# A change to a kernel

A Trainium2 kernel in raw Bass. Each change is traced through the code before it is run; then its result is given, and at the end why.

## The inputs

From the reference program:

~~~python
kernel_name = 'mk_adaln_attn_ffn_d2_seqx_r8_00ec2e'
~~~

The reference program's inputs, by name, type and shape:

~~~text
x: float32 [4, 256, 256]
fside_BxSxS_0: float32 [4, 256, 256]
cond_512: float32 [4, 64]
L0_cond_w: float32 [256]
L0_cond_u: float32 [256]
L0_attn_Wq: float32 [256, 256]
L0_attn_bq: float32 [256]
L0_attn_Wk: float32 [256, 256]
L0_attn_bk: float32 [256]
L0_attn_Wv: float32 [256, 256]
L0_attn_bv: float32 [256]
L0_attn_Wo: float32 [256, 256]
L0_attn_bo: float32 [256]
L0_cond2_w: float32 [256]
L0_cond2_u: float32 [256]
L0_ffn_W1: float32 [1024, 256]
L0_ffn_b1: float32 [1024]
L0_ffn_W2: float32 [256, 1024]
L0_ffn_b2: float32 [256]
L1_cond_w: float32 [256]
L1_cond_u: float32 [256]
L1_attn_Wq: float32 [256, 256]
L1_attn_Wk: float32 [256, 256]
L1_attn_Wv: float32 [256, 256]
L1_attn_Wb: float32 [256, 16]
L1_attn_bb: float32 [16]
L1_attn_Wo: float32 [256, 256]
L1_cond2_w: float32 [256]
L1_cond2_u: float32 [256]
L1_ffn_wg: float32 [256, 8]
L1_ffn_fc1_w: float32 [8, 256, 1024]
L1_ffn_fc1_b: float32 [8, 1024]
L1_ffn_fc2_w: float32 [8, 1024, 256]
L1_ffn_fc2_b: float32 [8, 256]
~~~

## The kernel

This version passes the check below. Parts that the changes do not touch are left out, as marked.

~~~python
from contextlib import ExitStack
import numpy as np
import concourse.bass as bass
from concourse import mybir
F32 = mybir.dt.float32
BF16 = mybir.dt.bfloat16
I32 = mybir.dt.int32
ALU = mybir.AluOpType
ACT = mybir.ActivationFunctionType
AX = mybir.AxisListType
P = 128
B, T, D = 4, 256, 256
N = B * T
CT = D // P
H = 16
HD = D // H
HALF = HD // 2
QT = T // P
VW = HD + 1
NV = 3
GH = 4
NG = H // GH
HID = 1024
MT = HID // P
E = 8
CAP = 2 * N // E
TD = 64
NT = N // P
BLK = 32
NB = P // BLK
PAIRS_Q = (0, 0, 1, 1, 0, 2)
PAIRS_K = (0, 1, 0, 1, 2, 0)
SROWS = len(PAIRS_Q) * HD
MROWS = SROWS + 2
MASKED = -1e30
NO_KEY = 1e20
TWO_BF16_ONES = float(np.array([0x3F803F80], np.uint32).view(np.float32)[0])
EXP30 = float(np.exp(np.float32(30.0)))
ROUND = 12582912.0
QMAX = 7.0
THRESHOLD = 0.05
SCORE_SCALE = 1.0 / HD ** 0.5
RINGS = {
# ... lines 44 to 54 left out
}
def interleave(first, second):
    o = []
    for i in range(max(len(first), len(second))):
        o += first[i:i + 1] + second[i:i + 1]
    return o
def make_order():
    def groups(kind, layer, b):
        return [(kind, layer, b, j) for j in range(NG)]
    o = [("wkv", 0, 0), ("wkv", 0, 1), ("weigh", 0, 0), ("gate", 0, 0), ("proj", 0, 0), ("weigh", 0, 1), ("gate", 0, 1),
         ("proj", 0, 1), ("wkv", 0, 2)] + groups("scores", 0, 0) + [("max", 0, 0), ("weigh", 0, 2)]
    for b in range(B):
        if b + 2 < B:
            o += [("gate", 0, b + 2), ("proj", 0, b + 2)]
        o += [("probs", 0, b, 0), ("probs", 0, b, 1)]
        if b + 1 < B:
            o.append(("scores", 0, b + 1, 0))
        o += [("probs", 0, b, 2), ("probs", 0, b, 3)]
        if b + 1 < B:
            o += [("scores", 0, b + 1, j) for j in range(1, NG)] + [("max", 0, b + 1)]
        o += [("pv", 0, b), ("wkv", 1, b)]
        if b == 0:
            o += [("wkv", 0, 3), ("otr", 0, b), ("weigh", 1, 0), ("oT", 0, b), ("wo", 0, b), ("gate", 1, b),
                  ("weigh", 0, 3), ("wkv", 2, b), ("largest", 0), ("largest", 1), ("weigh", 2, b)]
# ... lines 79 to 90 left out
                                                                                 ("gate", 2, 1)]
    o += groups("kscores", 1, 0) + [("kmax", 1, 0), ("proj", 1, 1), ("beta", 1)]
    o += groups("kprobs", 1, 0) + [("den", 0), ("blocks", 0)]
    for b in range(B):
        ahead = []
        if b + 1 < B:
            ahead += groups("kscores", 1, b + 1) + [("kmax", 1, b + 1)]
        ahead += groups("scores", 1, b) + [("max", 1, b)]
        if b + 1 < B:
            ahead += groups("kprobs", 1, b + 1)
        late = groups("probs", 1, b)
        invert = [("den", b + 1), ("blocks", b + 1)] if b + 1 < B else []
        solve = [("inverse", b)]
        for s in range(QT * NB):
            if s:
                solve.append(("gather", b, s))
            solve.append(("solve", b, s))
        if b == 0:
            o += ahead + late + interleave(solve, invert)
            late = []
        elif b + 1 == B:
            o += interleave(solve, ahead + late)
            late = []
        else:
            o += interleave(solve, ahead + invert)
        if b + 2 < B:
            o += [("gate", 2, b + 2), ("proj", 1, b + 2), ("beta", b + 2)]
        o += late + [("pv", 1, b), ("otr", 1, b), ("oT", 1, b), ("wo", 1, b), ("gate", 3, b)]
    o += [("route",)] + [("ytok", i) for i in range(B)] + [("rank",)] + [("xtok", i) for i in range(B)]
    o += [("dispT", 0), ("up", 0, 0), ("dispT", 1), ("up", 0, 1)]
    for e in range(E):
# ... lines 122 to 130 left out
ORDER = make_order()
# ... lines 132 to 135 left out
    for step in ORDER:
        use = RINGS.get(step[0])
# ... lines 138 to 141 left out
        slot = n % 2
# ... lines 143 to 147 left out
USE = count_rings()
NUMBER = {}
for _step in ORDER:
    NUMBER[_step] = sum(1 for s in NUMBER if s[0] == _step[0])
CONSTS = {"ident": P, "tri": P, "ones": P, "cos": T, "sin": CT * T, "masks": 4 * P, "rev": E,
          "trash": 2 * NT}
CONST_W = sum(CONSTS.values())
CONST_AT = {}
# ... lines 156 to 159 left out
COLS = {"w": 4 * CT, "u": 4 * CT, "bq": CT, "bk": CT, "bo": CT, "b1": MT, "b2": CT, "fb1": E * MT}
COL_W = sum(COLS.values())
COL_AT = {}
# ... lines 163 to 166 left out
def program(nc, d):
    with ExitStack() as ctx:
        def sem(name):
            return ctx.enter_context(nc.semaphore(name))
        words = (nc.sbuf_usable_end - nc.sbuf_base) // 4 - 16
        arena = ctx.enter_context(nc.sbuf_tensor("arena", [P, words], F32))
        psum = ctx.enter_context(nc.psum_tensor("psum", [P, 8, 512], F32))
        top = [0]
        def take(n, at=None):
            if at is None:
                at, top[0] = top[0], top[0] + n
                assert top[0] <= words, (top[0], words)
            return arena[:, at:at + n]
        def v3(ap, a):
            return ap.rearrange("p (a b) -> p a b", a=a)
# ... lines 182 to 188 left out
        QK, KQ, QK_STRICT, KQ_STRICT = range(4)
# ... lines 190 to 193 left out
        small = take(80)
        xT = v3(take(CT * N), CT)
        G = [v3(take(CT * N), CT) for _ in range(2)]
        wq, wk, wv, wo = (v3(take(CT * D), CT) for _ in range(4))
# ... lines 198 to 214 left out
        uaug = uflat[:, 0:QT * H * VW].rearrange("p (t h e) -> p t h e", t=QT, h=H)
        prob = take(H * (T + P)).rearrange("p (h t) -> p h t", h=H)
        otok = v3(take(QT * D), QT)
        oT = v3(take(CT * T), CT)
# ... lines 219 to 230 left out
        kprob = [take(H * (T + P)).rearrange("p (h t) -> p h t", h=H) for _ in range(2)]
# ... lines 232 to 234 left out
        invT = [take(BLK * BLK) for _ in range(2)]
        cT = take(BLK)
        beta = [take(QT * H) for _ in range(2)]
        cc = [take(QT * H) for _ in range(2)]
        nbias = take(QT * H)
        zz, zt = (c_["masks"][:, i * D:(i + 1) * D] for i in range(2))
        top[0] = max(top[0], e_end)
        def oraw(layer, b):
            return oraw0 if layer == 0 else kprob[b % 2][:, 0:4, 0:T].rearrange("p h t -> p h t")
        top_all = top[0]
        top[0] = r1
        fcw = [(v3(take(CT * HID), CT), v3(take(MT * D), MT)) for _ in range(2)]
        hE = [v3(take(MT * CAP), MT) for _ in range(2)]
        b2b = v3(take(E * D), E)
        ytok = v3(take(NT * D), NT)
        xtok = v3(take(NT * D), NT)
        dtok = [v3(take(2 * D), 2) for _ in range(2)]
        dT = [v3(take(CT * CAP), CT) for _ in range(2)]
        eo = [v3(take(2 * D), 2) for _ in range(2)]
        got = [v3(take(NT * D), NT) for _ in range(2)]
        outt = v3(take(NT * D), NT)
        rt = take(24 * NT * E)
        idx = take(4 * NT).bitcast(I32)
        zero = take(D)
        assert top[0] <= words, (top[0], words)
        top[0] = max(top[0], top_all)
        rows_order = [s for s in ORDER if s[0] in ("max", "kmax")]
        tern_flat = take(CT * HID, at=r1 + 4 * (H * T // 2))
        oraw0 = take(QT * H * 32, at=r1 + 5 * (H * T // 2))
        def tern_tmp(i):
            return v3(tern_flat, (CT, MT)[i])
        def x_count(g, b):
            return (g - 1) * B + b + 1
        def stack_count(name, layer, b):
            n = b // 2 + 1
            if layer and name != "kq":
                n += B // 2
            return 16 * len(PAIRS_Q) * CT * n
        def row_count(name, layer, b):
            n = b // 2 + 1
            if layer and name == "q":
                n += B // 2
            return 16 * 2 * QT * n
        R = {}
        rt_at = [0]
        def ra(n):
            rt_at[0] += n
            return rt[:, rt_at[0] - n:rt_at[0]]
# ... lines 283 to 292 left out
        def big(slot, bank):
            return psum[:, 3 * slot + bank, :]
        def wide(slot):
            return psum[:, 3 * slot:3 * slot + 2, :]
        def single(slot):
            return psum[:, 6 + slot, :]
        loaded = {k: sem(f"loaded_{k}") for k in
                  ("const", "cond", "fs", "x", "att0", "tern", "att1")}
        written = {"big": sem("big_psum_written"), "small": sem("small_psum_written")}
# ... lines 302 to 307 left out
        ek_ready = sem("ek_ready")
        euk_ready = sem("euk_ready")
        euk_used = sem("euk_used")
        scanned = sem("recurrences_ready")
        summed = sem("sums_ready")
        oraw_ready = sem("attended_raw")
        nbias_ready = sem("minus_max_ready")
# ... lines 315 to 341 left out
        blocks_ready = sem("blocks_ready")
        inv_ready = sem("inverses_ready")
        invT_ready = sem("inverses_T_ready")
        z_ready = sem("rhs_ready")
        u_ready = sem("solved_ready")
        coef_ready = sem("coefficients_ready")
        zeroed = sem("zero_rows_ready")
        disp_zero = sem("dispatch_zeroed")
        ytok_ready, xtok_ready = sem("ytok_ready"), sem("xtok_ready")
        logits_exp_in, logits_exp = sem("logits_in"), sem("logits_exp")
        choice_ready = sem("choice_ready")
        rt_ready = sem("indices_ready")
        scattered = sem("scattered")
        w_loaded = [sem(f"expert_weights_{i}") for i in range(2)]
        b2_loaded = sem("expert_bias_loaded")
        dtok_loaded = [sem(f"dispatched_{i}") for i in range(2)]
        dT_ready = sem("dispatched_T")
# ... lines 359 to 365 left out
        def bt(b):
            return slice(b * T, (b + 1) * T)
        def n_before(step, kind=None):
            return NUMBER[step]
        @block.sync
        def _(sp):
            sp.dma_start(cond, d["cond"].rearrange("(o b) t -> o b t", o=1).to_broadcast([P, B, TD])).then_inc(loaded["cond"], 16)
            sp.dma_start(cols, d["columns"]).then_inc(loaded["const"], 16)
            sp.dma_start(fsT, d["fsT"]).then_inc(loaded["fs"], 16)
            sp.dma_start(const, d["consts"]).then_inc(loaded["const"], 16)
            sp.dma_start(xT, d["xT"]).then_inc(loaded["x"], 16)
            for w_, n_ in ((wq, "wq0"), (wk, "wk0"), (wv, "wv0"), (wo, "wo0")):
                sp.dma_start(w_, d[n_]).then_inc(loaded["att0"], 16)
            sp.dma_start(bvb, d["bv"].rearrange("(o c) -> o c", o=1).to_broadcast([P, D])).then_inc(loaded["att0"], 16)
            sp.dma_start(bbb, d["bb"].rearrange("(o c) -> o c", o=1).to_broadcast([P, H])).then_inc(loaded["att0"], 16)
            sp.dma_start(wb, d["wb"]).then_inc(loaded["att0"], 16)
            sp.dma_start(w1, d["w1T"]).then_inc(loaded["tern"], 16)
            sp.dma_start(w2, d["w2T"]).then_inc(loaded["tern"], 16)
            n_stack = {k: 0 for k in stacked}
            n_rows = 0
            experts_loaded = 0
            def load_expert(e):
                if e >= 2:
                    sp.wait_ge(written["big"], USE["down", e - 2][2] + 1)
                sp.dma_start(fcw[e % 2][0], d["fc1"][e]).then_inc(w_loaded[e % 2], 16)
                sp.dma_start(fcw[e % 2][1], d["fc2"][e]).then_inc(w_loaded[e % 2], 16)
            def load_dispatched(e):
                if e >= 2:
                    sp.wait_ge(written["big"], USE["dispT", e - 2][2] + 1)
                sp.dma_start(dtok[e % 2], d["disp"][e * CAP:(e + 1) * CAP, :].rearrange("(s p) c -> p s c", p=P)
                             ).then_inc(dtok_loaded[e % 2], 16)
            for step in ORDER:
                kind = step[0]
                if kind == "proj":
# ... lines 400 to 417 left out
                    for name, _, _ in names:
                        sp.wait_ge(stacked[name, par], n_stack[name, par])
                    sp.nop().then_inc(parts_used, 1)
                elif kind in ("max", "kmax"):
                    _, layer, b = step
# ... lines 423 to 425 left out
                    for pt in range(2):
                        for t in range(QT):
                            r = (pt * QT + t) * H
                            sp.dma_start(stack[name, b % 2][SROWS + pt:SROWS + pt + 1, :, t * P:(t + 1) * P],
                                         src[r:r + H, :]).then_inc(mrows[name, b % 2], 16)
                elif kind == "route":
                    sp.wait_ge(gated, NUMBER["gate", 3, B - 1] + 1)
                    load_expert(0)
                    load_expert(1)
                    sp.dma_start(b2b, d["fb2"].rearrange("(o e) c -> o e c", o=1).to_broadcast([P, E, D])).then_inc(b2_loaded, 16)
                    sp.wait_ge(zeroed, 1)
                    sp.dma_start(d["disp"][0:E * CAP, :].rearrange("(p a) c -> p a c", p=P),
                                 zero[:, :].unsqueeze(1).to_broadcast([P, E * CAP // P, D])).then_inc(disp_zero, 16)
                elif kind == "dispT":
                    if step[1] == 0:
                        sp.wait_ge(scattered, 16 * 2 * NT)
                        load_dispatched(0)
                        load_dispatched(1)
                elif kind == "down":
                    e = step[1]
                    if e + 2 < E:
                        load_dispatched(e + 2)
                        load_expert(e + 2)
                    sp.wait_ge(eo_ready, e + 1)
                    sp.dma_start(d["eo"][e * CAP:(e + 1) * CAP, :].rearrange("(s p) c -> p s c", p=P), eo[e % 2]
                                 ).then_inc(eo_stored[e % 2], 16)
# ... lines 452 to 457 left out
        def _(pe):
            def acquire(step):
                ring, slot, n, before = USE[step]
                for e in ("act", "dve"):
                    if before[e]:
                        pe.wait_ge(freed[ring, slot, e], before[e])
                return slot
            def mm(out, lhsT, rhs, start=True, stop=True):
                return nc.tensor.matmul(out, lhsT, rhs, start=start, stop=stop)
            def wrote(step, ins):
                ins.then_inc(written[USE[step][0]], 1)
            count = {}
            for step in ORDER:
# ... lines 471 to 552 left out
                elif kind == "pv":
# ... lines 554 to 558 left out
                    else:
                        pe.wait_ge(u_ready, QT * NB * (b + 1))
                        val = uflat
                    slot = acquire(step)
# ... lines 563 to 568 left out
                elif kind == "otr":
                    _, layer, b = step
                    pe.wait_ge(oraw_ready, layer * B + b + 1)
                    slot = acquire(step)
                    raw = oraw0.rearrange("p (g t) -> p g t", g=4) if layer == 0 else oraw(1, b)
                    for t in range(QT):
                        for g in range(4):
                            last = nc.tensor.transpose(wide(slot)[:, t, g * P:(g + 1) * P], raw[:, g, t * P:(t + 1) * P],
                                                       ident)
                    wrote(step, last)
                elif kind == "oT":
                    _, layer, b = step
                    pe.wait_ge(o_ready, layer * B + b + 1)
                    slot = acquire(step)
                    out = v3(big(slot, 0), CT)
# ... lines 584 to 608 left out
                elif kind == "fc2":
                    _, h, c = step
                    pe.wait_ge(hid_ready, MT * (h + 1))
                    slot = acquire(step)
                    for m in range(MT):
                        last = mm(big(slot, 0), w2[:, m, c * P:(c + 1) * P], hid[:, m, h * 512:(h + 1) * 512],
                                  m == 0, m == MT - 1)
                    wrote(step, last)
                elif kind == "gather":
                    _, b, s = step
                    t, r = divmod(s, NB)
                    pe.wait_ge(u_ready, QT * NB * b + s)
                    slot = acquire(step)
                    kp, u = kprob[b % 2], uaug
                    rows = slice(r * BLK, (r + 1) * BLK)
                    for h in range(H):
                        out = single(slot)[rows, h * HD:(h + 1) * HD]
                        if t == 0:
                            last = mm(out, kp[0:r * BLK, h, rows], u[0:r * BLK, 0, h, 0:HD])
                        else:
                            last = mm(out, kp[:, h, P + r * BLK:P + (r + 1) * BLK], u[:, 0, h, 0:HD], True, r == 0)
                            if r:
                                last = mm(out, kp[0:r * BLK, h, T + r * BLK:T + (r + 1) * BLK],
                                          u[0:r * BLK, 1, h, 0:HD], False, True)
                    wrote(step, last)
                elif kind == "solve":
                    _, b, s = step
                    t, r = divmod(s, NB)
                    if s == 0:
                        pe.wait_ge(invT_ready, b + 1)
                        pe.wait_ge(kprobs_ready, NG * (b + 1))
                    pe.wait_ge(z_ready, QT * NB * b + s + 1)
                    slot = acquire(step)
                    rows = slice(r * BLK, (r + 1) * BLK)
# ... lines 643 to 675 left out
                elif kind == "dispT":
                    e = step[1]
                    pe.wait_ge(dtok_loaded[e % 2], 16 * (e // 2 + 1))
                    slot = acquire(step)
                    out = v3(big(slot, 0), CT)
# ... lines 681 to 685 left out
                elif kind == "up":
                    _, e, half = step
                    if half == 0:
                        pe.wait_ge(dT_ready, e + 1)
                        pe.wait_ge(w_loaded[e % 2], 32 * (e // 2 + 1))
                    slot = acquire(step)
                    out = wide(slot).rearrange("p a (m t) -> p (a m) t", m=2)
                    for mm_ in range(MT // 2):
                        m = half * (MT // 2) + mm_
                        for ci in range(CT):
                            last = mm(out[:, mm_, :], fcw[e % 2][0][:, ci, m * P:(m + 1) * P], dT[e % 2][:, ci, :],
                                      ci == 0, ci == CT - 1)
                    wrote(step, last)
                elif kind == "down":
                    e = step[1]
                    pe.wait_ge(hE_ready, 2 * e + 2)
                    slot = acquire(step)
                    out = v3(big(slot, 0), 2)
                    for s in range(2):
                        for m in range(MT):
                            last = mm(out[:, s, :], hE[e % 2][:, m, s * P:(s + 1) * P], fcw[e % 2][1][:, m, :],
                                      m == 0, m == MT - 1)
                    wrote(step, last)
        @block.scalar
        def _(act):
            own = [0]
            def step_(ins):
                own[0] += 1
                ins.then_inc(act_own, 1)
            def settle():
                act.wait_ge(act_own, own[0])
            def filled(step):
                ring, slot, n, before = USE[step]
                act.wait_ge(written[ring], n + 1)
                return slot
            def give_back(step, ins):
                ring, slot, n, before = USE[step]
                ins.then_inc(freed[ring, slot, "act"], 1)
            A = nc.scalar.activation
# ... lines 725 to 732 left out
            for step in ORDER:
# ... lines 734 to 790 left out
                elif kind in ("probs", "kprobs"):
# ... lines 792 to 794 left out
                    if kind == "probs":
                        dst = prob
                        if b or layer:
                            pl, pb = (layer, b - 1) if b else (0, B - 1)
                            act.wait_ge(written["big"], USE["pv", pl, pb][2] + 1)
                    else:
                        dst = kprob[b % 2]
                        if b >= 2:
                            act.wait_ge(written["small"], USE["gather", b - 2, QT * NB - 1][2] + 1)
                            act.wait_ge(written["big"], USE["otr", 1, b - 2][2] + 1)
                        elif b == 0 and j == 0:
                            act.wait_ge(gate_ready, NUMBER["weigh", 3, B - 1] + 1)
                            act.wait_ge(written["big"], USE["fc2", 1, CT - 1][2] + 1)
                    hs = slice(j * GH, (j + 1) * GH)
                    step_(A(dst[:, hs, 0:T], wide(slot).rearrange("p a (h t) -> p (a h) t", h=2), ACT.Exp,
# ... lines 810 to 813 left out
                    act.wait_ge(freed[ring, sl, "act"], before["act"] + 1)
                    act.nop().then_inc(probs_ready if kind == "probs" else kprobs_ready, 1)
                elif kind == "kscores":
                    _, layer, b, j = step
                    slot = filled(step)
                    act.wait_ge(nbias_ready, NUMBER[step] + 1)
                    if j == 0 and b >= 2:
                        act.wait_ge(z_ready, QT * NB * (b - 1))
                    for t in range(QT):
                        for jj in range(GH):
                            h = j * GH + jj
# ... lines 825 to 827 left out
                                s_ = wide(slot)[:, jj // 2, (jj % 2) * T:(jj % 2 + 1) * T]
                            n = t * H + h
                            ins = A(s_, s_, ACT.Exp, bias=nbias[:, n:n + 1], scale=SCORE_SCALE,
                                    accum_out=cc[b % 2][:, n:n + 1])
                            if t == QT - 1 and jj == GH - 1:
                                give_back(step, ins)
                elif kind == "pv":
# ... lines 835 to 837 left out
                    if layer == 0:
                        if b:
                            act.wait_ge(written["big"], USE["otr", 0, b - 1][2] + 1)
                        dst = oraw0.rearrange("p (a c) -> p a c", a=2)
                        src = wide(slot)
                    else:
                        act.wait_ge(written["small"], USE["gather", b, QT * NB - 1][2] + 1)
                        act.wait_ge(blocks_ready, b + 1)
                        dst = oraw(1, b)
                        src = wide(slot).rearrange("p a (g t) -> p (a g) t", g=2)
                    give_back(step, A(dst, src, ACT.Copy))
                    ring, sl, nn, before = USE[step]
                    act.wait_ge(freed[ring, sl, "act"], before["act"] + 1)
                    act.nop().then_inc(oraw_ready, 1)
                elif kind == "oT":
                    slot = filled(step)
                    n = NUMBER[step]
                    if n:
                        prev = [s for s in ORDER if s[0] == "wo"][n - 1]
                        act.wait_ge(written["big"], USE[prev][2] + 1)
                    give_back(step, A(oT, v3(big(slot, 0), CT), ACT.Copy))
                    ring, sl, nn, before = USE[step]
                    act.wait_ge(freed[ring, sl, "act"], before["act"] + 1)
                    act.nop().then_inc(oT_ready, 1)
                elif kind == "ternary":
                    i = step[1]
# ... lines 864 to 913 left out
        def _(dve):
            V = nc.vector
            own = [0]
            def st(ins):
                own[0] += 1
                ins.then_inc(dve_own, 1)
            def settle():
                dve.wait_ge(dve_own, own[0])
            def link(ins):
                st(ins)
                settle()
            def filled(step):
                ring, slot, n, before = USE[step]
                dve.wait_ge(written[ring], n + 1)
                return slot
            def give_back(step, ins):
                ring, slot, n, before = USE[step]
                ins.then_inc(freed[ring, slot, "dve"], 1)
            def after_give_back(step):
                ring, slot, n, before = USE[step]
                dve.wait_ge(freed[ring, slot, "dve"], before["dve"] + 1)
# ... lines 935 to 956 left out
            for step in ORDER:
# ... lines 958 to 1173 left out
                elif kind == "den":
                    b = step[1]
                    ring, sl, nn, before = USE["kscores", 1, b, NG - 1]
                    dve.wait_ge(freed[ring, sl, "act"], before["act"] + 1)
                    link(V.tensor_scalar_max(cc[b % 2], cc[b % 2], 1e-20))
                    link(V.reciprocal(cT, cc[b % 2]))
                    link(V.tensor_tensor(cc[b % 2], cT, beta[b % 2], ALU.mult))
                elif kind == "blocks":
                    b = step[1]
                    if b:
                        dve.wait_ge(inv_ready, b)
                    if b >= 2:
                        dve.wait_ge(written["small"], USE["solve", b - 2, QT * NB - 1][2] + 1)
                    blk_src = invT[b % 2]
                    ring, sl, nn, before = USE["kprobs", 1, b, NG - 1]
                    dve.wait_ge(freed[ring, sl, "act"], before["act"] + 1)
                    st(V.transpose(cT, cc[b % 2]))
                    kp = kprob[b % 2]
                    for r in range(NB):
                        rows = slice(r * BLK, (r + 1) * BLK)
# ... lines 1194 to 1198 left out
                    V.transpose(blkA.rearrange("p (i j) -> p i j", i=BLK),
                                blk_src.rearrange("p (n i) -> p i n", i=BLK)).then_inc(blocks_ready, 1)
                    dve.wait_ge(blocks_ready, b + 1)
                elif kind == "inverse":
                    b = step[1]
                    dve.wait_ge(inv_ready, b + 1)
                    if b >= 2:
                        dve.wait_ge(written["small"], USE["solve", b - 2, QT * NB - 1][2] + 1)
                    V.transpose(invT[b % 2].rearrange("p (n i) -> p i n", i=BLK),
                                blkX.rearrange("p (i j) -> p i j", i=BLK)).then_inc(invT_ready, 1)
                    dve.wait_ge(invT_ready, b + 1)
                    ring, sl, nn, before = USE["proj", 1, b]
                    dve.wait_ge(freed[ring, sl, "act"], before["act"] + 1)
                    rows = slice(0, BLK)
                    V.tensor_copy(v3(zz[rows, :], H), vaug[b % NV][rows, 0, :, 0:HD]).then_inc(z_ready, 1)
                elif kind == "gather":
                    _, b, s = step
                    t, r = divmod(s, NB)
                    rows = slice(r * BLK, (r + 1) * BLK)
                    slot = filled(step)
                    cb = cc[b % 2][rows, t * H:(t + 1) * H].unsqueeze(2).to_broadcast([BLK, H, HD])
                    give_back(step, V.tensor_tensor(v3(zt[rows, :], H), v3(single(slot)[rows, 0:H * HD], H), cb,
                                                    ALU.mult))
                    after_give_back(step)
                    V.tensor_tensor(v3(zz[rows, :], H), vaug[b % NV][rows, t, :, 0:HD], v3(zt[rows, :], H),
                                    ALU.subtract).then_inc(z_ready, 1)
                elif kind == "solve":
                    _, b, s = step
# ... lines 1227 to 1229 left out
                    if s == 0 and b:
                        dve.wait_ge(written["big"], USE["pv", 1, b - 1][2] + 1)
                    give_back(step, V.tensor_copy(uaug[rows, t, :, 0:HD], v3(single(slot)[rows, 0:H * HD], H)))
                    after_give_back(step)
                    V.nop().then_inc(u_ready, 1)
                elif kind == "route":
                    slot = filled(step)
                    lg = v3(single(slot)[:, 0:NT * E], NT)
                    def e8(ap):
                        return ap.unsqueeze(2).to_broadcast([P, NT, E])
                    def r3(k):
                        return v3(R[k], NT)
                    st(V.memset(zero, 0.0))
                    settle()
                    V.nop().then_inc(zeroed, 1)
                    link(V.reduce_max(R["mx"], lg, AX.X))
                    give_back(step, V.tensor_tensor(r3("logit"), lg, e8(R["mx"]), ALU.subtract))
                    after_give_back(step)
                    V.nop().then_inc(logits_exp_in, 1)
                    dve.wait_ge(logits_exp, 1)
                    link(V.reduce_sum(R["sum"], r3("exp"), AX.X))
# ... lines 1251 to 1268 left out
                        st(V.tensor_tensor(R["gate"][s], R["m"][s], R["tmp"][1], ALU.mult))
# ... lines 1270 to 1295 left out
                        link(V.tensor_tensor(R["slot"][s], R["base"][s], R["tmp"][0], ALU.add))
# ... lines 1297 to 1304 left out
                        link(V.tensor_tensor(R["gate"][s], R["gate"][s], R["valid"][s], ALU.mult))
# ... lines 1306 to 1333 left out
                    link(V.scalar_tensor_tensor(out=outt[:, t, :], in0=got[0][:, t, :], scalar=R["gate"][0][:, t:t + 1],
                                                in1=xtok[:, t, :], op0=ALU.mult, op1=ALU.add))
                    V.scalar_tensor_tensor(out=outt[:, t, :], in0=got[1][:, t, :], scalar=R["gate"][1][:, t:t + 1],
                                           in1=outt[:, t, :], op0=ALU.mult, op1=ALU.add).then_inc(out_ready, 1)
        @block.gpsimd
        def _(pool):
            own = [0]
            def link(ins):
                own[0] += 1
                ins.then_inc(pool_own, 1)
                pool.wait_ge(pool_own, own[0])
            RED = bass.bass_isa.ReduceOp
            G_ = nc.gpsimd
            def ones_rows(layer):
                for par in range(2):
                    two = stack["k", par][SROWS:MROWS, :, :].rearrange("p h t -> p (h t)").bitcast(F32)
                    G_.memset(two, TWO_BF16_ONES).then_inc(ones_ready, 1)
                    pool.wait_ge(ones_ready, 2 * layer + par + 1)
            ones_rows(0)
            for step in ORDER:
                kind = step[0]
                if kind == "wkv":
                    _, c, b = step
                    n = NUMBER[step]
                    scan, gk = scans[n % 2], gks[n % 2]
                    pool.wait_ge(scanned, n + 1)
                    link(G_.tensor_tensor(scan[0], scan[0], scan[1], ALU.add))
                    link(G_.tensor_tensor(scan[2], scan[2], scan[3], ALU.add))
                    pool.wait_ge(euk_used, n + 1)
                    link(G_.tensor_tensor(scan[2], scan[2], gk, ALU.add))
                    link(G_.tensor_tensor(gk, gk, fsT[:, :, bt(b)], ALU.mult))
                    G_.tensor_tensor(scan[0], scan[0], gk, ALU.add).then_inc(summed, 1)
                    pool.wait_ge(summed, n + 1)
                elif kind == "largest":
# ... lines 1368 to 1433 left out
def _tables():
# ... lines 1435 to 1438 left out
    of = p // H
# ... lines 1440 to 1445 left out
    out["rev"] = np.tile(E - np.arange(E), (P, 1))
    out["trash"] = E * CAP + np.arange(2 * NT)[None, :] * P + p[:, None]
    return np.concatenate([np.asarray(out[k], np.float32) for k in CONSTS], axis=1)
def _rows(a):
    return np.ascontiguousarray(a.reshape(-1, P, a.shape[-1]).transpose(1, 0, 2))
def _col(a):
    return a.reshape(-1, P).T
def kernel(**inputs):
# ... lines 1454 to 1469 left out
    for layer in range(2):
# ... lines 1471 to 1474 left out
    for name, arr in arrays.items():
        arrays[name] = np.ascontiguousarray(arr)
        d[name] = nc.dram_tensor(name, arr.shape, mybir.dt.from_np(arr.dtype), kind="ExternalInput").ap()
    d["disp"] = nc.dram_tensor("dispatched", (E * CAP + 2 * N, D), F32, kind="Internal").ap()
    d["eo"] = nc.dram_tensor("expert_rows", (E * CAP, D), F32, kind="Internal").ap()
    d["out"] = nc.dram_tensor("out", (N, D), F32, kind="ExternalOutput").ap()
# ... lines 1481 to 1484 left out
~~~

## The check

Each version is built for the chip and then run in the instruction-level simulator with its race detector on. The run must end, and the outputs must be finite and agree with the reference within bounds. A version can fail by a data race, a semaphore race, a deadlock, NaN or inf, wrong values, a read of memory that it has not written, or a refusal by the build. The simulator fills memory that was never written with NaN and refuses most reads of bytes that still belong to an earlier tile.

## Change 1, to the kernel above

~~~diff
--- before.py
+++ after.py
@@ -17,6 +17,7 @@
 HALF = HD // 2
 QT = T // P
 VW = HD + 1
+NW = 3
 NV = 3
 GH = 4
 NG = H // GH
@@ -62,16 +63,16 @@
     def groups(kind, layer, b):
         return [(kind, layer, b, j) for j in range(NG)]
     o = [("wkv", 0, 0), ("wkv", 0, 1), ("weigh", 0, 0), ("gate", 0, 0), ("proj", 0, 0), ("weigh", 0, 1), ("gate", 0, 1),
-         ("proj", 0, 1), ("wkv", 0, 2)] + groups("scores", 0, 0) + [("max", 0, 0), ("weigh", 0, 2)]
+         ("wkv", 0, 2)] + groups("scores", 0, 0) + [("max", 0, 0), ("proj", 0, 1), ("weigh", 0, 2)]
     for b in range(B):
-        if b + 2 < B:
-            o += [("gate", 0, b + 2), ("proj", 0, b + 2)]
         o += [("probs", 0, b, 0), ("probs", 0, b, 1)]
         if b + 1 < B:
             o.append(("scores", 0, b + 1, 0))
         o += [("probs", 0, b, 2), ("probs", 0, b, 3)]
         if b + 1 < B:
             o += [("scores", 0, b + 1, j) for j in range(1, NG)] + [("max", 0, b + 1)]
+        if b + 2 < B:
+            o += [("gate", 0, b + 2), ("proj", 0, b + 2)]
         o += [("pv", 0, b), ("wkv", 1, b)]
         if b == 0:
             o += [("wkv", 0, 3), ("otr", 0, b), ("weigh", 1, 0), ("oT", 0, b), ("wo", 0, b), ("gate", 1, b),
@@ -91,31 +92,31 @@
                                                                                  ("gate", 2, 1)]
     o += groups("kscores", 1, 0) + [("kmax", 1, 0), ("proj", 1, 1), ("beta", 1)]
     o += groups("kprobs", 1, 0) + [("den", 0), ("blocks", 0)]
+    o += groups("scores", 1, 0) + [("max", 1, 0)] + groups("kscores", 1, 1) + [("kmax", 1, 1)]
+    o += groups("probs", 1, 0) + [("gate", 2, 2), ("proj", 1, 2), ("beta", 2)]
+    o += groups("kprobs", 1, 1)
     for b in range(B):
+        solve = [("inverse", b), ("solve", b, 0), ("gather", b, 1), ("solve", b, 1)]
+        if b + 1 < B:
+            solve[1:1] = [("den", b + 1), ("blocks", b + 1)]
+        for s in range(2, QT * NB):
+            solve += [("early", b, s), ("gather", b, s), ("solve", b, s)]
         ahead = []
         if b + 1 < B:
-            ahead += groups("kscores", 1, b + 1) + [("kmax", 1, b + 1)]
-        ahead += groups("scores", 1, b) + [("max", 1, b)]
+            ahead += groups("scores", 1, b + 1) + [("max", 1, b + 1)]
+        if b + 2 < B:
+            ahead += groups("kscores", 1, b + 2) + [("kmax", 1, b + 2)]
+        o += interleave(solve, [[]] * 3 + ahead)
+        if b + 2 < B:
+            o += groups("kprobs", 1, b + 2)
+        o += [("pv", 1, b)]
         if b + 1 < B:
-            ahead += groups("kprobs", 1, b + 1)
-        late = groups("probs", 1, b)
-        invert = [("den", b + 1), ("blocks", b + 1)] if b + 1 < B else []
-        solve = [("inverse", b)]
-        for s in range(QT * NB):
-            if s:
-                solve.append(("gather", b, s))
-            solve.append(("solve", b, s))
-        if b == 0:
-            o += ahead + late + interleave(solve, invert)
-            late = []
-        elif b + 1 == B:
-            o += interleave(solve, ahead + late)
-            late = []
-        else:
-            o += interleave(solve, ahead + invert)
-        if b + 2 < B:
-            o += [("gate", 2, b + 2), ("proj", 1, b + 2), ("beta", b + 2)]
-        o += late + [("pv", 1, b), ("otr", 1, b), ("oT", 1, b), ("wo", 1, b), ("gate", 3, b)]
+            o += groups("probs", 1, b + 1)
+        o += [("otr", 1, b)]
+        if b + 3 < B:
+            o += [("gate", 2, b + 3), ("proj", 1, b + 3), ("beta", b + 3)]
+        o += [("oT", 1, b), ("wo", 1, b), ("gate", 3, b)]
+    o = [s for s in o if s]
     o += [("route",)] + [("ytok", i) for i in range(B)] + [("rank",)] + [("xtok", i) for i in range(B)]
     o += [("dispT", 0), ("up", 0, 0), ("dispT", 1), ("up", 0, 1)]
     for e in range(E):
@@ -240,10 +241,10 @@
         zz, zt = (c_["masks"][:, i * D:(i + 1) * D] for i in range(2))
         top[0] = max(top[0], e_end)
         def oraw(layer, b):
-            return oraw0 if layer == 0 else kprob[b % 2][:, 0:4, 0:T].rearrange("p h t -> p h t")
+            return v3(oraw0 if layer == 0 else invT[b % 2], 4)
         top_all = top[0]
         top[0] = r1
-        fcw = [(v3(take(CT * HID), CT), v3(take(MT * D), MT)) for _ in range(2)]
+        fcw = [(v3(take(CT * HID), CT), v3(take(MT * D), MT)) for _ in range(NW)]
         hE = [v3(take(MT * CAP), MT) for _ in range(2)]
         b2b = v3(take(E * D), E)
         ytok = v3(take(NT * D), NT)
@@ -255,12 +256,12 @@
         outt = v3(take(NT * D), NT)
         rt = take(24 * NT * E)
         idx = take(4 * NT).bitcast(I32)
-        zero = take(D)
         assert top[0] <= words, (top[0], words)
         top[0] = max(top[0], top_all)
         rows_order = [s for s in ORDER if s[0] in ("max", "kmax")]
         tern_flat = take(CT * HID, at=r1 + 4 * (H * T // 2))
         oraw0 = take(QT * H * 32, at=r1 + 5 * (H * T // 2))
+        zero = oraw0[:, 0:D]
         def tern_tmp(i):
             return v3(tern_flat, (CT, MT)[i])
         def x_count(g, b):
@@ -352,7 +353,7 @@
         choice_ready = sem("choice_ready")
         rt_ready = sem("indices_ready")
         scattered = sem("scattered")
-        w_loaded = [sem(f"expert_weights_{i}") for i in range(2)]
+        w_loaded = [sem(f"expert_weights_{i}") for i in range(NW)]
         b2_loaded = sem("expert_bias_loaded")
         dtok_loaded = [sem(f"dispatched_{i}") for i in range(2)]
         dT_ready = sem("dispatched_T")
@@ -381,14 +382,17 @@
             sp.dma_start(wb, d["wb"]).then_inc(loaded["att0"], 16)
             sp.dma_start(w1, d["w1T"]).then_inc(loaded["tern"], 16)
             sp.dma_start(w2, d["w2T"]).then_inc(loaded["tern"], 16)
+            sp.wait_ge(zeroed, 1)
+            sp.dma_start(d["disp"][0:E * CAP, :].rearrange("(p a) c -> p a c", p=P),
+                         zero.unsqueeze(1).to_broadcast([P, E * CAP // P, D])).then_inc(disp_zero, 16)
             n_stack = {k: 0 for k in stacked}
             n_rows = 0
             experts_loaded = 0
             def load_expert(e):
-                if e >= 2:
-                    sp.wait_ge(written["big"], USE["down", e - 2][2] + 1)
-                sp.dma_start(fcw[e % 2][0], d["fc1"][e]).then_inc(w_loaded[e % 2], 16)
-                sp.dma_start(fcw[e % 2][1], d["fc2"][e]).then_inc(w_loaded[e % 2], 16)
+                for i, last in enumerate((("up", e - NW, 1), ("down", e - NW))):
+                    if e >= NW:
+                        sp.wait_ge(written["big"], USE[last][2] + 1)
+                    sp.dma_start(fcw[e % NW][i], d[("fc1", "fc2")[i]][e]).then_inc(w_loaded[e % NW], 16)
             def load_dispatched(e):
                 if e >= 2:
                     sp.wait_ge(written["big"], USE["dispT", e - 2][2] + 1)
@@ -430,12 +434,9 @@
                                          src[r:r + H, :]).then_inc(mrows[name, b % 2], 16)
                 elif kind == "route":
                     sp.wait_ge(gated, NUMBER["gate", 3, B - 1] + 1)
-                    load_expert(0)
-                    load_expert(1)
+                    for e in range(NW):
+                        load_expert(e)
                     sp.dma_start(b2b, d["fb2"].rearrange("(o e) c -> o e c", o=1).to_broadcast([P, E, D])).then_inc(b2_loaded, 16)
-                    sp.wait_ge(zeroed, 1)
-                    sp.dma_start(d["disp"][0:E * CAP, :].rearrange("(p a) c -> p a c", p=P),
-                                 zero[:, :].unsqueeze(1).to_broadcast([P, E * CAP // P, D])).then_inc(disp_zero, 16)
                 elif kind == "dispT":
                     if step[1] == 0:
                         sp.wait_ge(scattered, 16 * 2 * NT)
@@ -445,7 +446,8 @@
                     e = step[1]
                     if e + 2 < E:
                         load_dispatched(e + 2)
-                        load_expert(e + 2)
+                    if e + NW < E:
+                        load_expert(e + NW)
                     sp.wait_ge(eo_ready, e + 1)
                     sp.dma_start(d["eo"][e * CAP:(e + 1) * CAP, :].rearrange("(s p) c -> p s c", p=P), eo[e % 2]
                                  ).then_inc(eo_stored[e % 2], 16)
@@ -570,7 +572,7 @@
                     _, layer, b = step
                     pe.wait_ge(oraw_ready, layer * B + b + 1)
                     slot = acquire(step)
-                    raw = oraw0.rearrange("p (g t) -> p g t", g=4) if layer == 0 else oraw(1, b)
+                    raw = oraw(layer, b)
                     for t in range(QT):
                         for g in range(4):
                             last = nc.tensor.transpose(wide(slot)[:, t, g * P:(g + 1) * P], raw[:, g, t * P:(t + 1) * P],
@@ -614,23 +616,26 @@
                         last = mm(big(slot, 0), w2[:, m, c * P:(c + 1) * P], hid[:, m, h * 512:(h + 1) * 512],
                                   m == 0, m == MT - 1)
                     wrote(step, last)
-                elif kind == "gather":
+                elif kind in ("early", "gather"):
                     _, b, s = step
                     t, r = divmod(s, NB)
-                    pe.wait_ge(u_ready, QT * NB * b + s)
-                    slot = acquire(step)
-                    kp, u = kprob[b % 2], uaug
-                    rows = slice(r * BLK, (r + 1) * BLK)
+                    pe.wait_ge(u_ready, QT * NB * b + (s if kind == "gather" else s - 1))
+                    slot = acquire(("gather", b, s)) if kind == "early" or s == 1 else USE["gather", b, s][1]
+                    kp = kprob[b % 2]
+                    keys = ([(slice((r - 1) * BLK, r * BLK), t)] if r else [(slice(P - BLK, P), t - 1)])
+                    if kind == "early":
+                        keys = [(slice(0, P if r else P - BLK), 0)] if t else []
+                        if r > 1:
+                            keys.append((slice(0, (r - 1) * BLK), t))
                     for h in range(H):
-                        out = single(slot)[rows, h * HD:(h + 1) * HD]
-                        if t == 0:
-                            last = mm(out, kp[0:r * BLK, h, rows], u[0:r * BLK, 0, h, 0:HD])
-                        else:
-                            last = mm(out, kp[:, h, P + r * BLK:P + (r + 1) * BLK], u[:, 0, h, 0:HD], True, r == 0)
-                            if r:
-                                last = mm(out, kp[0:r * BLK, h, T + r * BLK:T + (r + 1) * BLK],
-                                          u[0:r * BLK, 1, h, 0:HD], False, True)
-                    wrote(step, last)
+                        out = single(slot)[r * BLK:(r + 1) * BLK, h * HD:(h + 1) * HD]
+                        for i, (rows, kt) in enumerate(keys):
+                            at = (T if kt else t * P) + r * BLK
+                            last = mm(out, kp[rows, h, at:at + BLK], uaug[rows, kt, h, 0:HD],
+                                      h == 0 and (s == 1 or (kind == "early" and i == 0)),
+                                      kind == "gather" and h == H - 1)
+                    if kind == "gather":
+                        wrote(step, last)
                 elif kind == "solve":
                     _, b, s = step
                     t, r = divmod(s, NB)
@@ -687,13 +692,13 @@
                     _, e, half = step
                     if half == 0:
                         pe.wait_ge(dT_ready, e + 1)
-                        pe.wait_ge(w_loaded[e % 2], 32 * (e // 2 + 1))
+                        pe.wait_ge(w_loaded[e % NW], 32 * (e // NW + 1))
                     slot = acquire(step)
                     out = wide(slot).rearrange("p a (m t) -> p (a m) t", m=2)
                     for mm_ in range(MT // 2):
                         m = half * (MT // 2) + mm_
                         for ci in range(CT):
-                            last = mm(out[:, mm_, :], fcw[e % 2][0][:, ci, m * P:(m + 1) * P], dT[e % 2][:, ci, :],
+                            last = mm(out[:, mm_, :], fcw[e % NW][0][:, ci, m * P:(m + 1) * P], dT[e % 2][:, ci, :],
                                       ci == 0, ci == CT - 1)
                     wrote(step, last)
                 elif kind == "down":
@@ -703,7 +708,7 @@
                     out = v3(big(slot, 0), 2)
                     for s in range(2):
                         for m in range(MT):
-                            last = mm(out[:, s, :], hE[e % 2][:, m, s * P:(s + 1) * P], fcw[e % 2][1][:, m, :],
+                            last = mm(out[:, s, :], hE[e % 2][:, m, s * P:(s + 1) * P], fcw[e % NW][1][:, m, :],
                                       m == 0, m == MT - 1)
                     wrote(step, last)
         @block.scalar
@@ -801,7 +806,6 @@
                         dst = kprob[b % 2]
                         if b >= 2:
                             act.wait_ge(written["small"], USE["gather", b - 2, QT * NB - 1][2] + 1)
-                            act.wait_ge(written["big"], USE["otr", 1, b - 2][2] + 1)
                         elif b == 0 and j == 0:
                             act.wait_ge(gate_ready, NUMBER["weigh", 3, B - 1] + 1)
                             act.wait_ge(written["big"], USE["fc2", 1, CT - 1][2] + 1)
@@ -838,14 +842,12 @@
                     if layer == 0:
                         if b:
                             act.wait_ge(written["big"], USE["otr", 0, b - 1][2] + 1)
-                        dst = oraw0.rearrange("p (a c) -> p a c", a=2)
-                        src = wide(slot)
+                        else:
+                            act.wait_ge(disp_zero, 16)
                     else:
-                        act.wait_ge(written["small"], USE["gather", b, QT * NB - 1][2] + 1)
-                        act.wait_ge(blocks_ready, b + 1)
-                        dst = oraw(1, b)
-                        src = wide(slot).rearrange("p a (g t) -> p (a g) t", g=2)
-                    give_back(step, A(dst, src, ACT.Copy))
+                        act.wait_ge(written["small"], USE["solve", b, QT * NB - 1][2] + 1)
+                        act.wait_ge(invT_ready, b + 1)
+                    give_back(step, A(oraw(layer, b), wide(slot).rearrange("p a (g t) -> p (a g) t", g=2), ACT.Copy))
                     ring, sl, nn, before = USE[step]
                     act.wait_ge(freed[ring, sl, "act"], before["act"] + 1)
                     act.nop().then_inc(oraw_ready, 1)
@@ -1183,7 +1185,7 @@
                     if b:
                         dve.wait_ge(inv_ready, b)
                     if b >= 2:
-                        dve.wait_ge(written["small"], USE["solve", b - 2, QT * NB - 1][2] + 1)
+                        dve.wait_ge(written["big"], USE["otr", 1, b - 2][2] + 1)
                     blk_src = invT[b % 2]
                     ring, sl, nn, before = USE["kprobs", 1, b, NG - 1]
                     dve.wait_ge(freed[ring, sl, "act"], before["act"] + 1)
@@ -1202,8 +1204,6 @@
                 elif kind == "inverse":
                     b = step[1]
                     dve.wait_ge(inv_ready, b + 1)
-                    if b >= 2:
-                        dve.wait_ge(written["small"], USE["solve", b - 2, QT * NB - 1][2] + 1)
                     V.transpose(invT[b % 2].rearrange("p (n i) -> p i n", i=BLK),
                                 blkX.rearrange("p (i j) -> p i j", i=BLK)).then_inc(invT_ready, 1)
                     dve.wait_ge(invT_ready, b + 1)
@@ -1239,9 +1239,6 @@
                         return ap.unsqueeze(2).to_broadcast([P, NT, E])
                     def r3(k):
                         return v3(R[k], NT)
-                    st(V.memset(zero, 0.0))
-                    settle()
-                    V.nop().then_inc(zeroed, 1)
                     link(V.reduce_max(R["mx"], lg, AX.X))
                     give_back(step, V.tensor_tensor(r3("logit"), lg, e8(R["mx"]), ALU.subtract))
                     after_give_back(step)
@@ -1349,6 +1346,8 @@
                     two = stack["k", par][SROWS:MROWS, :, :].rearrange("p h t -> p (h t)").bitcast(F32)
                     G_.memset(two, TWO_BF16_ONES).then_inc(ones_ready, 1)
                     pool.wait_ge(ones_ready, 2 * layer + par + 1)
+            G_.memset(zero, 0.0).then_inc(zeroed, 1)
+            pool.wait_ge(zeroed, 1)
             ones_rows(0)
             for step in ORDER:
                 kind = step[0]
~~~

### Trace

1. Hunks in diff order.
- `NW = 3` is new.
- `make_order` moves `proj`/`gate` of layer 0, `probs`/`scores`/`kscores`/`kprobs` of layer 1 and `beta`. It adds `early` steps and interleaves `scores(1,b+1)` and `kscores(1,b+2)` into solve `b`.
- `oraw(1,b)` moves from `kprob[b % 2]` to `invT[b % 2]`.
- `fcw` and `w_loaded` go to three copies.
- `zero` becomes an alias of `oraw0[:, 0:D]`. Its memset moves to Pool at the start and the `disp` zeroing DMA to the start of SP.
- `load_expert` waits per half, on `up` and `down` of `e - NW`.
- PE `otr` reads `oraw(layer, b)`.
- PE `gather` is split into `early` and `gather`, accumulating in one `single` bank.
- ACT `kprobs` drops the `otr` wait. ACT `pv` takes new waits.
- DVE `blocks` waits `otr` in place of `solve`. DVE `inverse` loses its solve wait. DVE `route` loses the memset.

2. Space. `fcw` grows by `CT*HID + MT*D` = 2048 + 2048 = 4096 words, and `zero` gives back 256. From `r1` the routed part is 12288 + 4096 + 3·2048 + 3·1024 + 4096 + 2048 + 1536 + 32 = 33312 words, about 130 KiB. The Trainium skill's SBUF page gives about 208 KiB usable per partition. `r1` depends on lines 198 to 214, which are left out, so the total cannot be formed.

3. `zero` alias. Pool runs `G_.memset(zero, 0.0).then_inc(zeroed, 1)` before its loop. SP waits `zeroed` at 1, then reads `zero`. Could ACT overwrite `oraw0` during that DMA? `pv(0,0)` carries `act.wait_ge(disp_zero, 16)`, the DMA's full count, so the DMA has landed. SP waits only for Pool's first instruction, so no cycle arises. Whether any unseen tile covers those words early is in left-out lines.

4. Expert weights. `load_expert(0..2)` has `e < NW`, so no wait. At `down` 0, `load_expert(3)` waits `up(0,1)` before refilling half 0 and `down(0)` before half 1; both are the last readers of `fcw[0]`. `up` 3 needs `w_loaded[0]` at 32·(3//3+1) = 64, which is two loads of two DMAs. For e = 7 the slot is 1 and the wait 32·3 = 96, matching loads 1, 4 and 7. The counts agree.

5. `oraw(1,b)` in `invT[b % 2]`. It has 1024 words, viewed as 4 × 256. Readers of `invT` in solve `b` must be done: `pv` waits `solve(b,7)` in `written["small"]`. The next writer, `blocks(b+2)`, waits `otr(1,b)`, which reads it. That also covers the removed `solve(b-2)` waits, because `otr` waits `oraw_ready`, which follows `pv`, which waits for the solve. `kprobs(b)` no longer shares memory with `oraw`; its remaining wait on `gather(b-2,7)` covers the last gather read. `pv(1,b-2)` reads `prob` and `uaug`. Closed.

6. PE accumulation. For s = 2 (t = 0, r = 2), `early` has keys rows 0:32 and h = 0 gets `first_mm`. The Trainium skill's PSUM page says that this clears the bank's bits in the written quadrant, partitions 64 to 95. Heads 1 to 15 then overwrite their own columns. `gather` adds rows 32:64 with start False. For s = 4 (t = 1, r = 0), `early` covers rows 0:96 of tile 0 and `gather` rows 96:128. For s = 6, `early` covers all of tile 0 plus rows 0:32 of tile 1, and `gather` rows 32:64. All keys are covered. For s = 1 there is no `early`, and `gather` itself acquires and starts. The slot belongs to `("gather", b, s)` and is acquired once. No fault here.

7. `cc[b % 2]` under the new order. ACT `kscores(1,b)` writes it with `accum_out=cc[b % 2]`, and DVE `gather(b,s)` reads it. Now `kscores(1,2)` sits inside solve 0, so both use `cc[0]`. What orders them? `if j == 0 and b >= 2: act.wait_ge(z_ready, QT * NB * (b - 1))`, untouched by the diff. With QT·NB = 2·4 = 8 and b = 2 the threshold is 8. `z_ready` rises once in `inverse(0)` and once per `gather(0,1..7)`, so 8 is reached only after DVE finishes `gather(0,7)`. The overwrite is protected, but ACT stops at `kscores(1,2,0)` until all of solve 0's gathers are done.

8. Can solve 0 finish with ACT stopped there? For b = 0, `solve` is: 0 inverse, 1 den(1), 2 blocks(1), 3 solve0, 4 gather1, 5 solve1, 6 early2, 7 gather2, 8 solve2, 9 early3, 10 gather3, 11 solve3, 12 early4, 13 gather4, and so on. `ahead` is four `scores(1,1)`, `max(1,1)`, four `kscores(1,2)` and `kmax(1,2)`. With `[[]] * 3` in front, `ahead[k]` follows `solve[k+3]`: `kscores(1,2,0)` after solve2, `,1` after early3, `,2` after gather3, `,3` after solve3.

PE issues in this order. The `kscores` steps use `wide(slot)`, banks 3·slot and 3·slot+1, so the big pair, with `slot = n % 2`. Group 0 takes one slot, group 1 the other. Group 2 needs group 0's slot again; `solve`, `gather` and `early` use `single`, so they do not shift that ring. PE's `acquire` waits `freed[ring, slot, "act"]`, and group 0's give-back comes from ACT's last `Exp` of that group: `if t == QT - 1 and jj == GH - 1: give_back(step, ins)`.

That ACT instruction lies behind the `z_ready` ≥ 8 wait. PE therefore blocks at `kscores(1,2,2)`, before gather4 to gather7. At that point `z_ready` is at most 4 (inverse, gather1, gather2, gather3).

9. Is there another way to 8? The printed `z_ready` increments are only those in `inverse` and `gather`, and PE's own wait `QT * NB * b + s + 1` fits exactly 8 per batch. The PE lines for `kscores` are left out; without acquiring, the group would overwrite a bank that ACT has not read. DVE follows the same order and would also meet `kscores(1,2,2)` before gather4, waiting for PE. In the old order `kscores(1,2)` ran after solve 0 had been issued whole, so the threshold was reachable. The cycle is closed: ACT waits for gather7, gather7 on PE stands behind `kscores(1,2,2)`, and that waits for ACT.

10. Remaining order. `probs(1,b+1)` comes after `pv(1,b)`, and its ACT wait on `pv` matches. `proj(1,3)` comes after `pv(1,0)`, so reuse of `vaug[0]` follows its gathers. `beta(2)` is ordered after `den(0)`, the last read of `beta[0]`. SP's waits for `proj` are left out. None of these comes before the block in step 8 in a way that would fail earlier.

11. Weighing. The cycle of step 8 does not depend on timing: ACT, PE and DVE stop for ever in iteration b = 0. The accumulation and the aliases close. The unformed space sum is the only possible earlier failure, and nothing printed shows it over the limit. The forecast is a deadlock.

Verdict before the run: it deadlocks (chance of passing: 6 in 100).

### Result

The version failed with a data race.

~~~text
PsumBankConflict: PSUM bank conflict (core 0): PE WRITE(psum) and the earlier PE WRITE(psum) both use PSUM bank 7, partitions 64-95, and nothing orders them: the earlier instruction is PE instruction #1367 and engine PE is only synchronized with PE instructions through #1335. PSUM collision: two Tensor Engine matmuls from different row tiles (stationary operands at SBUF partitions 0 and 32, tiling mode 32x32) write the same PSUM bank quadrant (partitions 64-95 and 64-95) without ordering. The PE array runs different row tiles of one tiling mode concurrently; on trn2 this is NRT error 1004 (PSUM_COLLISION) at 4 or more fp32 columns per matmul and silently wrong sums at 1-2 columns.
Prior Instruction I-2146 :  PE Matmult out=[dt.float32@psum_set+265968:[[4096, 32], [1, 16]]] in=[dt.float32@arena_set+28532:[[53205, 32], [1, 16]], dt.float32@arena_set+42052:[[53205, 32], [1, 32]]] start_tensor_calc=False stop_tensor_calc=False tile_size=(32, 32) tile_position=(0, 64) 
Current Instruction I-2166 :  PE Matmult wait:S[solved_ready]>=2 out=[dt.float32@psum_set+265728:[[4096, 32], [1, 16]]] in=[dt.float32@arena_set+1730837:[[53205, 32], [1, 16]], dt.float32@arena_set+1738852:[[53205, 32], [1, 32]]] start_tensor_calc=False stop_tensor_calc=False tile_size=(32, 32) tile_position=(32, 64) 
~~~

## Trying a fix

The message names two matmuls that add to partitions 64-95 of bank 7. The earlier (#1367, I-2146) has its stationary operand at partition 0, as in `early` of s = 2 (`kp` rows 0:32). The later waits `solved_ready` >= 2 and starts at partition 32, as in `gather` of s = 2. The change split one sum over two row tiles; `u_ready` never covers `early`, so PE is synchronized only through #1335. The pairs of s = 3, 4, 6 and 7 are split alike. A repair needs a completion count on each `early` that its `gather` awaits; the shared sum stays. Steps 7 to 9 of the trace also hold: ACT's `z_ready` wait in `kscores` closes a cycle in solve 0. A third `cc` copy lets that wait look three batches back.

~~~diff
--- before.py
+++ after.py
@@ -237,5 +237,5 @@
         cT = take(BLK)
         beta = [take(QT * H) for _ in range(2)]
-        cc = [take(QT * H) for _ in range(2)]
+        cc = [take(QT * H) for _ in range(3)]
         nbias = take(QT * H)
         zz, zt = (c_["masks"][:, i * D:(i + 1) * D] for i in range(2))
@@ -346,4 +346,5 @@
         z_ready = sem("rhs_ready")
         u_ready = sem("solved_ready")
+        early_written = sem("early_written")
         coef_ready = sem("coefficients_ready")
         zeroed = sem("zero_rows_ready")
@@ -621,4 +622,6 @@
                     t, r = divmod(s, NB)
                     pe.wait_ge(u_ready, QT * NB * b + (s if kind == "gather" else s - 1))
+                    if kind == "gather" and s > 1:
+                        pe.wait_ge(early_written, NUMBER["early", b, s] + 1)
                     slot = acquire(("gather", b, s)) if kind == "early" or s == 1 else USE["gather", b, s][1]
                     kp = kprob[b % 2]
@@ -637,4 +640,6 @@
                     if kind == "gather":
                         wrote(step, last)
+                    else:
+                        last.then_inc(early_written, 1)
                 elif kind == "solve":
                     _, b, s = step
@@ -822,6 +827,6 @@
                     slot = filled(step)
                     act.wait_ge(nbias_ready, NUMBER[step] + 1)
-                    if j == 0 and b >= 2:
-                        act.wait_ge(z_ready, QT * NB * (b - 1))
+                    if j == 0 and b >= 3:
+                        act.wait_ge(z_ready, QT * NB * (b - 2))
                     for t in range(QT):
                         for jj in range(GH):
@@ -833,5 +838,5 @@
                             n = t * H + h
                             ins = A(s_, s_, ACT.Exp, bias=nbias[:, n:n + 1], scale=SCORE_SCALE,
-                                    accum_out=cc[b % 2][:, n:n + 1])
+                                    accum_out=cc[b % 3][:, n:n + 1])
                             if t == QT - 1 and jj == GH - 1:
                                 give_back(step, ins)
@@ -1178,7 +1183,7 @@
                     ring, sl, nn, before = USE["kscores", 1, b, NG - 1]
                     dve.wait_ge(freed[ring, sl, "act"], before["act"] + 1)
-                    link(V.tensor_scalar_max(cc[b % 2], cc[b % 2], 1e-20))
-                    link(V.reciprocal(cT, cc[b % 2]))
-                    link(V.tensor_tensor(cc[b % 2], cT, beta[b % 2], ALU.mult))
+                    link(V.tensor_scalar_max(cc[b % 3], cc[b % 3], 1e-20))
+                    link(V.reciprocal(cT, cc[b % 3]))
+                    link(V.tensor_tensor(cc[b % 3], cT, beta[b % 2], ALU.mult))
                 elif kind == "blocks":
                     b = step[1]
@@ -1190,5 +1195,5 @@
                     ring, sl, nn, before = USE["kprobs", 1, b, NG - 1]
                     dve.wait_ge(freed[ring, sl, "act"], before["act"] + 1)
-                    st(V.transpose(cT, cc[b % 2]))
+                    st(V.transpose(cT, cc[b % 3]))
                     kp = kprob[b % 2]
                     for r in range(NB):
@@ -1217,5 +1222,5 @@
                     rows = slice(r * BLK, (r + 1) * BLK)
                     slot = filled(step)
-                    cb = cc[b % 2][rows, t * H:(t + 1) * H].unsqueeze(2).to_broadcast([BLK, H, HD])
+                    cb = cc[b % 3][rows, t * H:(t + 1) * H].unsqueeze(2).to_broadcast([BLK, H, HD])
                     give_back(step, V.tensor_tensor(v3(zt[rows, :], H), v3(single(slot)[rows, 0:H * HD], H), cb,
                                                     ALU.mult))
~~~

Each `gather` with s > 1 now starts after its `early` has completed, six counts per batch. `kscores` of batch 2 writes the fresh `cc[2]`, and batch 3 waits `z_ready` at 8, which solve 0 has reached before. The third copy takes 32 words and one semaphore is added. The risk is a left-out use of `cc[b % 2]`, a tight space total, or a further fault of the new order in left-out waits. Success is somewhat more likely than failure. Chance of passing: 66 in 100.

The patched version passed the check.

The run confirms that the counted wait orders `early` before `gather`: a cure, not run on a chip. The message shows the fault only for s = 2. At s = 6 the last piece of `early` also has 32 rows from partition 0, and `gather` has 32 rows from partition 32. At s = 3, 4 and 7 the starts differ too, but the pieces differ in height (64 or 96 rows or more against 32), and the message speaks of row tiles of one tiling mode, so "split alike" is shown for the starts and not for a conflict. At s = 5 both start at partition 0, and the wait there is more than this rule asks. The count is also one repair among others: `early` and `gather` in separate banks would not meet either. The `cc` hunks were not tested alone. Their cycle is only likely, since PE's `kscores` lines are left out, so "Steps 7 to 9 of the trace also hold" claimed too much. The pass shows no left-out use of `cc[b % 2]` that fails this check, and the space total fits.

## Why change 1 failed

The rule is in the message and in the Trainium skill's PSUM page: different row tiles of one tiling mode may not write one bank quadrant at once, and software must order them. Disjoint columns do not help. A chip that overlaps these two, with 16 fp32 columns each, raises error 1004.

Before the change, every stationary slice of `gather` started at partition 0 (`kp[0:r * BLK, ...]`, `kp[:, ...]`), hence one row-tile start.

The trace in hindsight. Step 6 went wrong. It quoted rows 0:32 and 32:64 for s = 2, checked `first_mm` and key coverage, and ended "No fault here". It did not ask whether the two pieces can run at once. The partition starts, the output rows and the lone `u_ready` wait were printed, and the PSUM page's row-tile rule decides against them. The TensorE page's statement that matmuls complete in program order does not remove the conflict, since that page also has row tiles run concurrently.

The cycle of steps 7 to 9 follows only if PE acquires a slot for each `kscores` group, as step 9 infers. Step 11 ranked the cycle first, yet `gather` 2 precedes even `kscores(1,2,0)`, so the conflict is met earlier. Its "The accumulation and the aliases close" is false for the accumulation, and the space sum was not "the only possible earlier failure".

To carry over. When a matmul accumulation is split by contraction rows, compare the stationary operands' start partitions: pieces in different row tiles of one tiling mode that write one PSUM bank quadrant need a completion wait or an explicit drain between them, even on the same engine and in disjoint columns.
